# A change to a kernel

A Trainium2 kernel in raw Bass. Each change is traced through the code before it is run; then its result is given, and at the end why.

## The inputs

The reference program's inputs, by name, type and shape:

~~~text
x: float32 [128, 64, 128]
ctx_1024: float32 [128, 64, 128]
mask_BxSxS2_bf1: bool [128, 64, 64]
g_xattn: float32 [4]
g_ffn: float32 [4]
L0_xattn_Wq: float32 [128, 1024]
L0_xattn_Wk: float32 [128, 1024]
L0_xattn_Wv: float32 [128, 1024]
L0_xattn_Wo: float32 [1024, 128]
L0_ffn_W_sw: float32 [128, 8]
L0_ffn_b_sw: float32 [8]
L0_ffn_W1: float32 [8, 128, 512]
L0_ffn_b1: float32 [8, 512]
L0_ffn_W2: float32 [8, 512, 128]
L0_ffn_b2: float32 [8, 128]
L1_xattn_wq: float32 [128, 128]
L1_xattn_bq: float32 [128]
L1_xattn_wk: float32 [128, 128]
L1_xattn_bk: float32 [128]
L1_xattn_wv: float32 [128, 128]
L1_xattn_bv: float32 [128]
L1_xattn_wo: float32 [128, 128]
L1_xattn_bo: float32 [128]
L1_ffn_w1: float32 [512, 128]
L1_ffn_b1: float32 [512]
L1_ffn_w2: float32 [128, 512]
L1_ffn_b2: float32 [128]
L2_xattn_Wq: float32 [128, 128]
L2_xattn_bq: float32 [128]
L2_xattn_Wk: float32 [128, 128]
L2_xattn_bk: float32 [128]
L2_xattn_Wv: float32 [128, 128]
L2_xattn_bv: float32 [128]
L2_xattn_Wo: float32 [128, 128]
L2_xattn_bo: float32 [128]
L2_ffn_router_kernel_DE: float32 [128, 8]
L2_ffn_kernel_gating_EDF: float32 [8, 128, 256]
L2_ffn_kernel_up_EDF: float32 [8, 128, 256]
L2_ffn_kernel_down_EFD: float32 [8, 256, 128]
L3_xattn_Wq: float32 [128, 128]
L3_xattn_bq: float32 [128]
L3_xattn_Wk: float32 [128, 128]
L3_xattn_bk: float32 [128]
L3_xattn_Wv: float32 [128, 128]
L3_xattn_bv: float32 [128]
L3_xattn_Wo: float32 [128, 128]
L3_xattn_bo: float32 [128]
L3_ffn_Wg: float32 [128, 8]
L3_ffn_W1: float32 [8, 128, 512]
L3_ffn_b1: float32 [8, 512]
L3_ffn_W2: float32 [8, 512, 128]
L3_ffn_b2: float32 [8, 128]
~~~

## The kernel

This version passes the check below. Parts that the changes do not touch are left out, as marked.

~~~python
from contextlib import ExitStack
import numpy as np
import concourse.bass as bass
from concourse import mybir
P = 128
ALU = mybir.AluOpType
ACT = mybir.ActivationFunctionType
F32 = mybir.dt.float32
BF16 = mybir.dt.bfloat16
U8 = mybir.dt.uint8
I32 = mybir.dt.int32
U32 = mybir.dt.uint32
AX = mybir.AxisListType
BATCH, SEQ, D = 128, 64, 128
TOKENS = BATCH * SEQ
TILES = TOKENS // P
# ... lines 17 to 19 left out
FF = 512
FF2 = 256
SLOTS = 512
# ... lines 23 to 31 left out
C_IDENT, C_TRI, C_ONES, C_JMASK, C_ECOL, C_BLK, C_ITEM = 0, 128, 256, 384, 388, 396, 412
C_AMASK = C_ITEM + TOP2_TILES
C_TOKEN = C_AMASK + 8
C_COLS = C_TOKEN + TILES
R_X, R_XN, R_TOKEN, R_FIRST, R_LOGITS = 0, D, 2 * D, 2 * D + 1, 2 * D + 4
ROW = R_LOGITS + EXPERTS
# ... lines 38 to 54 left out
        self.eng, self.items, self.t, self.i, self.unroll, self.depth = eng, items, t, i, unroll, depth
        self.counts = {}
    def live(self, s):
        return self.i is not None or 0 <= self.t - s < self.items
    def par(self, s, buffers=2):
        return (self.t - s) % buffers
    def item(self, s):
        return self.t - s if self.i is None else self.i * self.unroll + (self.t - s)
    def done(self, s):
        if self.i is None:
            return max(0, min(self.t - s + 1, self.items))
        if s not in self.counts:
            self.counts[s] = self.eng.to_reg(self.i * self.unroll + (self.t - s + 1))
        return self.counts[s]
# ... lines 69 to 80 left out
def pipeline(eng, items, depth, emit, unroll=2):
    for t in range(items + depth - 1):
        emit(Step(eng, items, t))
def wait(eng, sem, count):
    if not (isinstance(count, int) and count <= 0):
        eng.wait_ge(sem, count)
class Phase:
# ... lines 88 to 94 stand in the diff
    def sb(self, name, shape, dt=F32):
        return self.ctx.enter_context(self.nc.sbuf_tensor(f"{self.name}_{name}", shape, dt))
    def ps(self, name, shape, dt=F32):
        return self.ctx.enter_context(self.nc.psum_tensor(f"{self.name}_{name}", shape, dt))
    def sem(self, name):
        self.held.append(self.nc.alloc_semaphore(f"{self.name}_{name}"))
        return self.held[-1]
    def sems(self, names):
        return [self.sem(n) for n in names.split()]
def load_inputs(nc, g, t):
    with ExitStack() as ctx:
# ... lines 106 to 112 stand in the diff
            sp.dma_start(gates_raw[:, 4:8], t["g_ffn"].partition_broadcast(P)).then_inc(gates_in, 16)
            sp.dma_start(g.const[:, :], t["consts"]).then_inc(loaded, 16)
# ... lines 115 to 128 left out
class Head:
    def __init__(self, ph, g, rows):
        self.g, self.rows = g, rows
        self.got = ph.sb("got", [P, 2, 2, 2, D])
        self.term = ph.sb("term", [P, 2, 2, D])
        self.arrived = [ph.sem(f"arrived{k}") for k in range(2)]
        self.terms_done, self.partly, self.combined = ph.sems("terms_done partly combined")
    def load(self, sp, t, s):
        for k in range(2):
            if t.live(s):
                wait(sp, self.terms_done, t.done(s + 2))
# ... lines 140 to 160 stand in the diff
    def __init__(self, ph, g, gate_col, tot=None):
        self.g, self.gate_col, self.tot = g, gate_col, tot
# ... lines 163 to 184 left out
        T, E, V = TILES, EXPERTS, nc.vector
# ... lines 186 to 188 left out
        done = [0]
# ... lines 190 to 255 left out
class Router:
    def __init__(self, ph, g, w, bias, kind, slots, tiles):
        self.g, self.w, self.bias, self.kind, self.slots, self.tiles = g, w, bias, kind, slots, tiles
# ... lines 259 to 270 left out
        self.chosen, self.before, self.of_batch = ph.sb("chosen", wide, BF16), ph.sb("before", [P, EXPERTS], BF16), ph.sb("of_batch", [P, EXPERTS])
        self.counts, self.ranked = ph.sb("counts", wide), ph.sb("ranked", wide)
        self.expert_base = ph.sb("expert_base", narrow)
        self.rank, self.slot, self.lost = (ph.sb(n, narrow) for n in ("rank", "slot", "lost"))
        (self.w_in, self.part, self.stats, self.eps, self.rstd_done, self.xn_done,
         self.chosen_done, self.put_done, self.chained, self.totalled) = ph.sems(
            "router_w_in tail_part tail_stats tail_eps tail_rstd_done tail_xn_done "
            "chosen_done put_done chained totalled")
# ... lines 279 to 285 stand in the diff
            sp.dma_start(self.bias_s[:, :], self.bias.partition_broadcast(P)).then_inc(self.w_in, 16)
    def prepare(self, nc, dve):
        g = self.g
        nc.vector.memset(self.chosen[:, :, :], 0.0)
        nc.vector.memset(self.before[:, :], 0.0)
        nc.vector.tensor_scalar(self.rev[:, :], g.const[:, C_ECOL:C_ECOL + EXPERTS], -1.0, float(EXPERTS), ALU.mult, ALU.add)
        nc.vector.tensor_scalar(self.base[:, :], g.const[:, C_ECOL:C_ECOL + EXPERTS], float(REGION), -1.0,
                                ALU.mult, ALU.add).then_inc(self.chained, 1)
        dve.wait_ge(self.chained, 1)
    def batch(self, t, s):
        return t.live(s) and (t.t - s) % self.nb == self.nb - 1
    def depth(self):
        return 5 + self.nb
# ... lines 299 to 358 left out
    def dve(self, nc, dve, t, s, updated, n_updated, read, n_read):
        g, k, V = self.g, self.tiles, nc.vector
# ... lines 361 to 425 left out
        if t.live(s + 1):
            wait(dve, self.rstd_done, n1)
            for tile in range(k):
                last = V.tensor_scalar(
                    g.xn[:, t.item(s + 1) * k + tile, :], g.x[:, t.item(s + 1) * k + tile, :],
                    self.mv[:, t.par(s + 1), tile, 0:1], self.rstd[:, t.par(s + 1), tile:tile + 1], ALU.subtract, ALU.mult)
            last.then_inc(self.xn_done, 1)
    def chain(self, count, name):
# ... lines 434 to 443 stand in the diff
def attention_split(nc, g, name, gate_col, wq, bq, wk, bk, wv, bv, wo, bo, kind, mask=None, head=None, stream=None, router=None, weights=None, out=None):
    ITEMS = TILES // 2
    SCALE = float(1.0 / np.sqrt(np.float32(8)))
    HIDE = float(2.0 ** 100)
    folded, stable = kind == "masked", kind == "stable"
    STAT, NORM, TURN, PROJ = 1, 2, 3, 4
    SCORE, PROB, OUT, STREAM = (5, 6, 7, 8) if stable else (5, 7, 8, 9)
    SLOTS_QK, SLOTS_CTX = 4, 8
    LAST = STREAM + 1
    with ExitStack() as ctx:
        ph = Phase(nc, ctx, name)
        head = head and Head(ph, g, head)
        tail = router and Router(ph, g, *router, 2)
        weigh = weights and Weigh(ph, g, weights)
        wq_s, wk_s, wv_s = ph.sb("wq", [P, D]), ph.sb("wk", [P, D]), ph.sb("wv", [P, D])
        wo_s = ph.sb("wo", [P, 2, D]) if folded else ph.sb("wo", [P, D])
        bq_s, bk_s, bq_scaled = ph.sb("bq", [P, 1]), ph.sb("bk", [P, 1]), ph.sb("bq_scaled", [P, 1])
        bk_masked = ph.sb("bk_masked", [P, 4])
        bv_s, bv_three, bo_s = ph.sb("bv", [P, 1]), ph.sb("bv_three", [P, 3]), ph.sb("bo", [1, D])
        bias, bias_rest = ph.sb("bias", [3, 2, D]), ph.sb("bias_rest", [3, 2, D])
        bias_part, bias_rows = ph.sb("bias_part", [3, 3, 2, D], BF16), ph.sb("bias_rows", [3, 2, D], BF16)
        minus_ones = ph.sb("minus_ones", [P, 64], BF16)
        ctx_t = ph.sb("ctx_t", [P, SLOTS_CTX, 256])
# ... lines 467 to 469 left out
        q_t, k_t = ph.sb("q_t", [P, SLOTS_QK, 256]), ph.sb("k_t", [P, SLOTS_QK, 256])
        q_m = ph.sb("q_m", [P, SLOTS_QK, 4, 256])
        k_m = None if stable else ph.sb("k_m", [P, SLOTS_QK, 4, 256])
        val = ph.sb("val", [P, 2, 2, 16, 2, 9])
# ... lines 474 to 477 left out
            split, top_d = ph.sb("split", [P, 4, 4, 8], BF16), ph.sb("top_d", [P, 2, 8, P], BF16)
# ... lines 479 to 481 left out
            mask_raw = ph.sb("mask_raw", [P, 2, TILES, 64], U8)
            hide = ph.sb("hide", [P, 2, TILES, 64], BF16)
        X, Z = ph.ps("X", [P, 4, 512]), ph.ps("Z", [P, 4, 512])
# ... lines 485 to 490 left out
        (weights_in, cleared, widened, bias_filled, bias_copied, bias_chained, ready, hidden, stats_part, stats_done, eps_done, rstd_done, xn_done, xv_filled, xv_drained, qk_filled, q_ready, qk_drained,
         scored, s_filled, top_done, hi_done, rest_done, mid_done, split_done, top_filled, diag_done, p_filled, relu_done, plus_done, log_done, prob_done, joined,
         o_filled, recip_done, o_drained, turned_filled, turned_drained, wo_filled, wo_drained, ranks_filled, ranks_drained) = ph.sems(
            "weights_in cleared widened bias_filled bias_copied bias_chained ready hidden stats_part stats_done eps_done rstd_done xn_done xv_filled xv_drained qk_filled q_ready qk_drained "
            "scored s_filled top_done hi_done rest_done mid_done split_done top_filled diag_done p_filled relu_done plus_done log_done prob_done joined "
            "o_filled recip_done o_drained turned_filled turned_drained wo_filled wo_drained ranks_filled ranks_drained")
        ctx_in = [ph.sem(f"ctx_in{k}") for k in range(SLOTS_CTX)]
# ... lines 498 to 504 stand in the diff
        T0 = STREAM
        DEPTH = LAST + 5 if tail else LAST
        XV_BEATS, TURNED_FROM = ITEMS + PROB - TURN, T0 + 2 if folded else OUT
        TURNED_BEATS = (ITEMS + (T0 + 2 if tail else OUT)) - TURNED_FROM
        RANKS_BEATS = ITEMS + 1
        def turns(t):
            return (not folded and t.live(OUT)) or (tail and t.live(T0 + 2))
        def ranks(t):
            return tail and (t.live(T0 + 3) or tail.batch(t, T0 + 4))
        def reused(t, s, slots):
# ... lines 515 to 520 stand in the diff
            sp.dma_start(bq_s[:, :], bq).then_inc(weights_in, 16)
            sp.dma_start(bk_s[:, :], bk).then_inc(weights_in, 16)
            if folded:
                sp.dma_start(bias[:, 0, :], bv.partition_broadcast(3)).then_inc(weights_in, 16)
                sp.dma_start(bias[:, 1, :], bo.partition_broadcast(3)).then_inc(weights_in, 16)
                for h in range(2):
                    sp.dma_start(wo_s[64 * h:64 * h + 64, :, :], wo).then_inc(weights_in, 16)
                for h in range(2):
                    sp.dma_start(mask_raw[:, h, :, :], mask[h]).then_inc(weights_in, 16)
            else:
                sp.dma_start(bv_s[:, :], bv.unsqueeze(1)).then_inc(weights_in, 16)
                sp.dma_start(bo_s[:, :], bo.unsqueeze(0)).then_inc(weights_in, 16)
# ... lines 533 to 560 stand in the diff
            if out is not None:
# ... lines 562 to 571 stand in the diff
                    tail.scatter(nc, pool, t, T0)
                if t.live(NORM):
                    wait(pool, stats_done, t.done(NORM))
                    nc.gpsimd.tensor_tensor(var_eps[:, t.par(NORM), :], mv[:, t.par(NORM), :, 1], g.eps[:, 0:2], ALU.add).then_inc(eps_done, 1)
                if tail:
                    tail.add_eps(nc, pool, t, T0 + 1)
                if t.live(NORM):
                    wait(pool, eps_done, t.done(NORM))
                    nc.gpsimd.tensor_tensor(rstd[:, t.par(NORM), :], var_eps[:, t.par(NORM), :], g.neg_half[:, 0:2],
                                            ALU.pow).then_inc(rstd_done, 1)
# ... lines 582 to 634 stand in the diff
                    xs = g.x[:, t.item(STREAM) * 2:t.item(STREAM) * 2 + 2, :]
                    V.scalar_tensor_tensor(xs, WO, g.gate[:, gate_col:gate_col + 1], xs,
                                           ALU.mult, ALU.add).then_inc(wo_drained, 1)
# ... lines 638 to 658 left out
            def step(t):
# ... lines 660 to 701 left out
                if t.live(PROB) and stable:
                    wait(dve, plus_done, 4 * t.done(PROB))
                    wait(dve, prob_done, t.done(PROB))
                    V.tensor_tensor(soft[:, t.par(PROB), :, :], soft[:, t.par(PROB), :, :], prob_t[:, t.par(PROB), :, :], ALU.add).then_inc(joined, 1)
                if t.live(NORM):
                    normalise(t)
                if not folded:
# ... lines 709 to 716 stand in the diff
        @block.scalar
        def _(act):
            if stable:
                nc.scalar.preload_act_table_set("natural_log_exp_and_others")
            def step(t):
# ... lines 722 to 757 left out
                if turns(t):
                    wait(act, turned_filled, beats(t.t, TURNED_FROM, TURNED_BEATS))
                    if not folded and t.live(OUT):
                        last = nc.scalar.copy(ctx_out_t[:, t.par(OUT), :, :, :].rearrange("p t b q -> p b t q"),
                                              TURNED[:, 0:256].rearrange("p (b t q) -> p b t q", b=2, t=2))
# ... lines 763 to 780 stand in the diff
            def bank_read(t, r):
                if stable:
                    wait(pe, plus_done, 4 * t.done(PROB) - 3 + r)
                else:
                    wait(pe, prob_done, 4 * t.done(PROB) - 3 + r)
            def step(t):
                wait(pe, xv_drained, beats(t.t - 1, TURN, XV_BEATS))
                wait(pe, o_drained, t.done(OUT + 1))
                if t.live(PROB):
                    slot = t.par(PROB, SLOTS_QK)
# ... lines 791 to 909 left out
            def stream_out(t):
                if t.live(STREAM):
# ... lines 912 to 917 left out
                    if folded:
                        for tile in range(2):
                            nc.tensor.matmul(WO[:, tile, :], ones_bf, bias_rows[:, 1, :], start=True, stop=False)
                        for c in range(2):
                            for b in range(2):
                                for tile in range(2):
                                    rows = slice(64 * tile, 64 * tile + 64)
                                    last = nc.tensor.matmul(WO[64 * b:64 * b + 64, tile, :], ctx_out[rows, t.par(STREAM), b, c:P:2],
                                                            wo_s[rows, c, :], start=False, stop=c == 1)
                    else:
                        nc.tensor.matmul(WO, ones_bf, bias_rows[:, 1, :].unsqueeze(1).broadcast_to([3, 2, D]), start=True, stop=False)
                        for tile in range(2):
# ... lines 930 to 937 stand in the diff
def attention_wide(nc, g, t_in, router, dropped, later):
    ITEMS, DEPTH = TILES, 8
    SCALE = 1.0 / 8.0
    with ExitStack() as ctx:
        ph = Phase(nc, ctx, "l0")
        tail = Router(ph, g, *router, 1)
        wq_s, wk_s = ph.sb("wq", [P, 8, P]), ph.sb("wk", [P, 8, P])
        wv_s, wo_s = ph.sb("wv", [P, 2, 512]), ph.sb("wo", [P, 2, 8, D])
        ctx_t = ph.sb("ctx_t", [P, 4, P])
# ... lines 947 to 949 left out
        q_t, k_t = ph.sb("q_t", [P, 2, 8, P]), ph.sb("k_t", [P, 2, 8, P])
        val = ph.sb("val", [P, 2, 2, 8, 64])
# ... lines 952 to 961 left out
        weights_in, ready, emptied, filled_first, filled_later, mix_done = ph.sems("weights_in ready emptied filled_first filled_later mix_done")
        mix_stored = [ph.sem(f"mix_stored{k}") for k in range(2)]
        UNROLL = tail.nb
        tail.slots_clear = (filled_first, 16 * FILLS)
        ctx_in = [ph.sem(f"ctx_in{k}") for k in range(4)]
# ... lines 967 to 970 left out
        NAMES = "k0 k1 q0 q1 pt0 pt1 v0 v1".split()
        BANK = dict(k0=0, k1=1, q0=2, q1=3, pt0=0, pt1=1, v0=2, v1=0)
        MISC = R[:, 3, :]
# ... lines 974 to 980 stand in the diff
            return t.eng.to_reg(t.i * 32 + 16 * ((t.t - s) // 4 + 1))
        @block.sync
        def _(sp):
            wo_v = t_in["L0_wo"].rearrange("(c p) d -> p c d", p=P)
            sp.dma_start(wq_s[:, :, :], t_in["L0_wq"].rearrange("d (c n) -> d c n", c=8)).then_inc(weights_in, 16)
# ... lines 986 to 992 left out
            def step(t):
                if t.live(2):
                    wait(sp, filled["v1"], t.done(6))
                    sp.dma_start(ctx_t[:, t.par(2, 4), :], g.ctx_t[:, bass.ds(t.item(2) * P, P)]).then_inc(ctx_in[t.par(2, 4)], 16)
                if t.t < FILLS:
                    sp.dma_start(slots_v[0][t.t], empty[:, :, 0:slots_v[0].shape[3]]).then_inc(filled_first, 16)
                elif t.t < 2 * FILLS:
                    sp.dma_start(slots_v[1][t.t - FILLS], empty[:, :, :]).then_inc(filled_later, 16)
                if t.live(11):
                    wait(sp, mix_done, t.done(11))
                    sp.dma_start(dropped[t.item(11) * P:t.item(11) * P + P], mixed[:, t.par(11), :]).then_inc(mix_stored[t.par(11)], 16)
# ... lines 1004 to 1008 left out
        def _(pool):
            def step(t):
                n0, n5 = t.done(0), t.done(5)
                if t.live(5):
                    wait(pool, recip_done, n5)
                    nc.gpsimd.tensor_tensor(prob[:, t.par(5, 4), :, :, :], prob[:, t.par(5, 4), :, :, :],
                                            recip[:, t.par(5), :, :].unsqueeze(3).broadcast_to([P, 8, 2, 64]), ALU.mult).then_inc(scaled, 1)
                if t.live(0):
                    wait(pool, stats_done, n0)
                    nc.gpsimd.tensor_tensor(var_eps[:, t.par(0):t.par(0) + 1], mv[:, t.par(0), 1:2], g.eps[:, 0:1],
                                            ALU.add).then_inc(eps_done, 1)
                    wait(pool, eps_done, n0)
                    nc.gpsimd.tensor_tensor(rstd[:, t.par(0):t.par(0) + 1], var_eps[:, t.par(0):t.par(0) + 1],
                                            g.neg_half[:, 0:1], ALU.pow).then_inc(rstd_done, 1)
# ... lines 1023 to 1030 stand in the diff
        def _(dve):
            nc.vector.memset(empty[:, :, :], 0.0).then_inc(emptied, 1)
            dve.wait_ge(emptied, 1)
            nc.vector.memset(empty[:, :, R_TOKEN:R_TOKEN + 1], NOWHERE).then_inc(emptied, 1)
            dve.wait_ge(weights_in, 96)
            nc.vector.tensor_copy(top[:, 0, 0:2], g.const[:, 0:2]).then_inc(ready, 1)
            tail.prepare(nc, dve)
            def step(t):
# ... lines 1039 to 1094 left out
            def step(t):
                n3, n4, n5, n6 = (t.done(s) for s in range(3, 7))
                def copy_out(name, count, out, scale=1.0):
                    wait(act, filled[name], count)
                    nc.scalar.activation(out, R[:, BANK[name], :].rearrange("p (c n) -> p c n", c=out.shape[1]), ACT.Copy,
                                         scale=scale).then_inc(drained[name], 1)
                if t.live(3):
                    copy_out("k0", n3, k_t[:, t.par(3), 0:4, :])
                    copy_out("q0", n3, q_t[:, t.par(3), 0:4, :], SCALE)
                    copy_out("q1", n3, q_t[:, t.par(3), 4:8, :], SCALE)
                if t.live(6):
                    copy_out("pt0", n6, prob_t[:, 0:4, :])
                    copy_out("pt1", n6, prob_t[:, 4:8, :])
                if t.live(5):
                    copy_out("v0", n5, val[:, t.par(5), 0, :, :])
                    copy_out("v1", n5, val[:, t.par(5), 1, :, :])
                if t.live(6):
                    wait(act, o_filled, n6)
                    for b in range(2):
                        rows = slice(64 * b, 64 * b + 64)
                        last = nc.scalar.copy(out_t[rows, t.par(6), :, b, :], O[rows, 0, :, :])
                    last.then_inc(o0_drained, 1)
                if t.live(4):
                    flat = prob[:, t.par(4, 4), :, :, :].rearrange("p h a k -> p (h a k)")
                    wait(act, s_drained, n4)
                    nc.scalar.activation(flat, flat, ACT.Exp).then_inc(prob_ready, 1)
# ... lines 1121 to 1123 left out
        def _(pe):
            def step(t):
# ... lines 1126 to 1185 left out
                if t.live(2) or t.live(7) or t.live(10) or t.live(11) or ranks_next:
# ... lines 1187 to 1205 left out
                    if ranks_next:
                        wait(pe, tail.chosen_done, t.batches(12, tail.nb))
                        last = tail.count(nc, pe, t, 8, MISC[:, 3 * P + 8:3 * P + 72])
# ... lines 1209 to 1215 stand in the diff
    FC = 2 if dynamic else 4
    C = ERF_C if kind == "gelu" else 1.0
# ... lines 1218 to 1223 stand in the diff
        b1_s, b1_scaled, b2_s = ph.sb("b1", [P, 2, 4]), ph.sb("b1_scaled", [P, 2, 4]), ph.sb("b2", [P, 2, D])
        hid = ph.sb("hid", [P, 2, FC, SLOTS])
        act_gate = ph.sb("act_gate", [P, FC, SLOTS])
# ... lines 1227 to 1230 left out
        X, Y, H = ph.ps("X", [P, 512]), ph.ps("Y", [P, 512]), ph.ps("H", [P, 4, 512])
# ... lines 1232 to 1235 left out
        h_filled = [ph.sem(f"h_filled{c}") for c in range(4)]
        h_drained = [ph.sem(f"h_drained{c}") for c in range(4)]
# ... lines 1238 to 1244 stand in the diff
        def x_landed(t, s):
            return 16 * ((t.t - s) // XS + 1) if t.t >= s else 0
        @block.sync
        def _(sp):
            def step(t):
# ... lines 1250 to 1286 left out
        def _(pool):
            def step(t):
                if t.live(4):
                    for k in range(SUB):
                        if k == 0:
                            wait(pool, y_drained, t.done(4))
# ... lines 1293 to 1298 stand in the diff
                pool.wait_ge(stored[k], 16 * SUB * ITEMS // 2)
        @block.vector
        def _(dve):
            V = nc.vector
            V.tensor_scalar(gate_c[:, :], gate, 1.0 / C, None, ALU.mult)
            V.memset(act_gate[:, :, :], 0.0).then_inc(go, 1)
            def step(t):
                n1, n2, n3 = t.done(1), t.done(2), t.done(3)
                bias_landed = t.landed(2, 2)
# ... lines 1308 to 1313 stand in the diff
                    wait(dve, summed, n3)
# ... lines 1315 to 1349 left out
                if t.live(3):
# ... lines 1351 to 1354 left out
                    else:
                        wait(dve, based, n3)
                        for k in range(SUB):
                            last = V.scalar_tensor_tensor(y[:, t.par(3), k, :], Y[:, P * k:P * k + P],
# ... lines 1359 to 1370 stand in the diff
        def _(act):
            def step(t):
                n2, n3 = t.done(2), t.done(3)
                if t.live(2):
                    if gated:
                        wait(act, shifted, n2)
                        nc.scalar.activation(soft[:, t.par(2, XS), :, :], soft[:, t.par(2, XS), :, :], ACT.Exp).then_inc(soft_ready, 1)
                    for c in range(FC):
                        wait(act, h_filled[c], n2)
                        if dynamic:
                            wait(act, h_drained[c + 2], n3)
                            nc.scalar.activation(act_gate[:, c, :], H[:, c, :], ACT.Silu).then_inc(gate_ready[c], 1)
                        else:
                            wait(act, b1_ready, n2)
                            nc.scalar.activation(hid[:, t.par(2), c, :], H[:, c, :], ACT.Gelu if kind == "gelu" else ACT.Relu,
                                                 bias=b1_scaled[:, t.par(2), c:c + 1], scale=C).then_inc(h_drained[c], 1)
# ... lines 1387 to 1424 left out
def bitlinear_ffn(nc, g, t_in):
    ITEMS, DEPTH, RING = TILES // 2, 12, 8
    gate_col = 5
    with ExitStack() as ctx:
        ph = Phase(nc, ctx, "bit")
        w_raw = [ph.sb("w1_raw", [P, FF]), ph.sb("w2_raw", [P, FF])]
        w_q = [ph.sb("w1_q", [P, FF], BF16), ph.sb("w2_q", [P, FF], BF16)]
        b1_s, b2_s = ph.sb("b1", [P, FF]), ph.sb("b2", [P, D])
# ... lines 1433 to 1436 left out
        xn, hid = ph.sb("xn", [P, 4, 2, D]), ph.sb("hid", [P, 4, 2, FF])
# ... lines 1438 to 1441 left out
        mult, deq = ph.sb("mult", [P, RING, 4]), ph.sb("deq", [P, RING, 4])
# ... lines 1443 to 1446 left out
        XT, H = ph.ps("XT", [P, 512]), ph.ps("H", [P, 2, FF])
        HT, Y, W = ph.ps("HT", [P, 8, P]), ph.ps("Y", [P, 512]), ph.ps("W", [P, 512])
        (weights_in, chained, w_summed, w_totalled, ready, stats_part, stats_done, xn_done, x_big, h_big, squared, means, widened,
         rooted, unit_part, unit_done, inverted, mult_done, scaled, x_rounded, xt_filled, xt_drained, h_filled, h_read,
         hid_done, h_ssq, h_rounded, ht_filled, ht_drained, y_filled, y_read, y_added) = ph.sems(
# ... lines 1452 to 1458 stand in the diff
            return max(0, min(t, ROOTS))
# ... lines 1460 to 1469 left out
        def _(pool):
            G_ = nc.gpsimd
            def step(t):
# ... lines 1473 to 1489 left out
                if t.t >= 3:
# ... lines 1491 to 1494 left out
                    G_.tensor_tensor(unit[:, :], big[:, t.t % 4, :], root[:, slot, 2:6], ALU.mult).then_inc(unit_part, 1)
# ... lines 1496 to 1498 left out
                    G_.tensor_tensor(inv[:, :], unit[:, :], neg_one[:, :], ALU.pow).then_inc(inverted, 1)
# ... lines 1500 to 1505 stand in the diff
        @block.vector
# ... lines 1507 to 1626 left out
            def step(t):
                if t.live(6):
                    wait(pe, xt_drained, t.done(6))
                    wait(pe, h_read, t.done(7))
                    for k in range(2):
                        last = nc.tensor.matmul(H[:, k, :], xq_t[:, t.par(6), k, :], w_q[0][:, :], start=True, stop=True)
                    last.then_inc(h_filled, 1)
                if t.live(5):
                    wait(pe, x_rounded, t.done(5))
                    for k in range(2):
                        last = nc.tensor.transpose(XT[:, P * k:P * k + P], x_round[:, t.par(5), k, :], ident)
                    last.then_inc(xt_filled, 1)
                if t.live(10):
                    wait(pe, h_rounded, t.done(10))
                    wait(pe, ht_drained, t.done(11))
                    for k in range(8):
                        last = nc.tensor.transpose(HT[:, k, :], h_round[:, t.par(10), k // 4, P * (k % 4):P * (k % 4) + P], ident)
                    last.then_inc(ht_filled, 1)
                if t.live(11):
                    if not t.live(10):
                        wait(pe, ht_drained, t.done(11))
                    if not t.live(6):
                        wait(pe, y_read, t.done(12))
                    for k in range(8):
                        last = nc.tensor.matmul(Y[:, P * (k // 4):P * (k // 4) + P], hq_t[:, t.par(11), k, :],
                                                w_q[1][:, P * (k % 4):P * (k % 4) + P], start=k % 4 == 0, stop=k % 4 == 3)
                    last.then_inc(y_filled, 1)
# ... lines 1654 to 1657 left out
def build(nc, t, out):
    with ExitStack() as ctx:
# ... lines 1660 to 1662 left out
        g.const = ctx.enter_context(nc.sbuf_tensor("const_table", [P, C_COLS], F32))
# ... lines 1664 to 1667 left out
        g.ctx_t = t["ctx_t"]
# ... lines 1669 to 1678 left out
        slots0, slots3 = dram("slots0", TOKENS, R_LOGITS), dram("slots3", TOKENS, ROW)
        g.slots = dram("slots2", EXPERTS * REGION, R_LOGITS - R_XN)
# ... lines 1681 to 1686 left out
        attention_split(nc, g, "l2", 2, t["L2_wq"], t["L2_bq"], t["L2_wk"], t["L2_bk"], t["L2_wv"], t["L2_bv"],
                         t["L2_wo"], t["L2_bo"], "masked", t["mask"], router=(t["F2_wg"], None, "top2", g.slots), weights=6)
# ... lines 1689 to 1695 stand in the diff
    m = a["mask_BxSxS2_bf1"].view(np.uint8)
# ... lines 1697 to 1738 left out
~~~

## The check

Each version is built for the chip and then run in the instruction-level simulator with its race detector on. The run must end, and the outputs must be finite and agree with the reference within bounds. A version can fail by a data race, a semaphore race, a deadlock, NaN or inf, wrong values, a read of memory that it has not written, or a refusal by the build. The simulator fills memory that was never written with NaN and refuses most reads of bytes that still belong to an earlier tile.

## Change 1, to the kernel above

~~~diff
--- before.py
+++ after.py
@@ -88,7 +88,11 @@
     def __init__(self, nc, ctx, name):
         self.nc, self.ctx, self.name = nc, ctx, name
         self.held = []
-        ctx.callback(self.clear)
+        self.old, Phase.left = Phase.left, self.held
+    left = []
+    def clear_old(self):
+        if self.old:
+            self.nc.clear_and_free_semaphores(self.old)
     def clear(self):
         self.nc.clear_and_free_semaphores(self.held)
         self.nc.all_engine_barrier()
@@ -106,7 +110,7 @@
         ph = Phase(nc, ctx, "setup")
         gates_raw = ph.sb("gates_raw", [P, 8])
         loaded, tanh_done, gates_in = ph.sems("loaded tanh_done gates_in")
-        block = ctx.enter_context(nc.Block())
+        block = ctx.enter_context(nc.Block(no_gpsimd_drain=True))
         @block.sync
         def _(sp):
             sp.dma_start(gates_raw[:, 0:4], t["g_xattn"].partition_broadcast(P)).then_inc(gates_in, 16)
@@ -140,21 +144,18 @@
                 first = k * TOKENS + t.item(s) * 2 * P
                 sp.dma_start(self.got[:, t.par(s), k, :, :], self.rows[first:first + 2 * P].rearrange("(t p) d -> p t d", p=P)).then_inc(
                     self.arrived[t.par(s)], 16)
-    def combine(self, nc, pool, t, s, ready, count):
+    def combine(self, nc, pool, t, s):
         g, par, n = self.g, t.par(s), t.done(s)
         tiles = slice(t.item(s) * 2, t.item(s) * 2 + 2)
         xs = g.x[:, tiles, :]
-        pool.wait_ge(ready, count)
         wait(pool, self.arrived[par], t.landed(s, 2))
         wait(pool, self.combined, t.done(s + 1))
         for k in range(2):
             last = nc.gpsimd.tensor_tensor(self.term[:, k, :, :], self.got[:, par, k, :, :], g.weight[k][:, tiles].unsqueeze(2).broadcast_to([P, 2, D]),
                                            ALU.mult)
         last.then_inc(self.terms_done, 1)
-        pool.wait_ge(ready, count)
         wait(pool, self.terms_done, n)
         nc.gpsimd.tensor_tensor(self.term[:, 0, :, :], self.term[:, 0, :, :], self.term[:, 1, :, :], ALU.add).then_inc(self.partly, 1)
-        pool.wait_ge(ready, count)
         wait(pool, self.partly, n)
         nc.gpsimd.tensor_tensor(xs, xs, self.term[:, 0, :, :], ALU.add).then_inc(self.combined, 1)
 class Weigh:
@@ -279,7 +280,8 @@
         self.sent = [ph.sem(f"sent{k}") for k in range(2)]
         self.slots_clear = None
         self.loads = 16 * (1 + (bias is not None))
-        self.ph, self.steps = ph, {}
+        links = {"first": (5, 6), "top2": (5, 12), "gated": (5, 5)}[kind]
+        self.steps = {(name, k): ph.sem(f"{name}{k}") for name, most in zip(("slots", "choice"), links) for k in range(1, most + 1)}
     def load(self, sp):
         sp.dma_start(self.w_s[:, :], self.w).then_inc(self.w_in, 16)
         if self.bias is not None:
@@ -434,10 +436,7 @@
         at = [0]
         def link():
             at[0] += 1
-            key = (name, at[0])
-            if key not in self.steps:
-                self.steps[key] = self.ph.sem(f"{name}{at[0]}")
-            return self.steps[key], count
+            return self.steps[name, at[0]], count
         return link
 def beats(t, first, n):
     return max(0, min(t - first + 1, n))
@@ -498,7 +497,7 @@
         q_masked = [ph.sem(f"q_masked{k}") for k in range(SLOTS_QK)]
         x_in = [ph.sem(f"x_in{k}") for k in range(8)] if stream is not None else None
         x_stored = ph.sem("x_stored")
-        block = ctx.enter_context(nc.Block())
+        block = ctx.enter_context(nc.Block(no_gpsimd_drain=True))
         ident = g.const[:, C_IDENT:C_IDENT + P]
         ones_bf = g.const_bf[0:3, C_ONES:C_ONES + P]
         LOADED = 16 * (8 + 3 * folded)
@@ -515,6 +514,29 @@
             return 16 * ((t.t - s) // slots + 1) if t.t >= s else 0
         @block.sync
         def _(sp):
+            def tokens(a, s, t):
+                return a[t.item(s) * 2 * P:t.item(s) * 2 * P + 2 * P].rearrange("(t p) d -> p t d", p=P)
+            def step(t):
+                if t.live(0) and x_in:
+                    sp.dma_start(g.x[:, t.item(0) * 2:t.item(0) * 2 + 2, :], tokens(stream, 0, t)).then_inc(x_in[t.par(0, 8)], 16)
+                if t.live(0) and head:
+                    head.load(sp, t, 0)
+                if t.live(2):
+                    wait(sp, xv_filled, beats(t.t - 10 + PROB, TURN, XV_BEATS) if t.t >= 10 else 0)
+                    slot = t.par(2, SLOTS_CTX)
+                    sp.dma_start(ctx_t[:, slot, :], g.ctx_t[:, t.item(2) * 256:t.item(2) * 256 + 256]).then_inc(ctx_in[slot], 16)
+                if t.live(PROJ):
+                    slot, before = t.par(PROJ, SLOTS_QK), PROJ + SLOTS_QK
+                    sp.wait_ge(cleared, 1)
+                    wait(sp, qk_drained if stable else q_ready, t.done(PROJ))
+                    wait(sp, p_filled, t.done(before))
+                    for j in range(4):
+                        sp.dma_start(q_m[j:P:4, slot, j, :], q_t[j:P:4, slot, :]).then_inc(q_masked[slot], 16)
+                if t.live(STREAM + 1) and out is not None:
+                    wait(sp, wo_drained, t.done(STREAM + 1))
+                    sp.dma_start(tokens(out, STREAM + 1, t), g.x[:, t.item(STREAM + 1) * 2:t.item(STREAM + 1) * 2 + 2, :]).then_inc(x_stored, 16)
+            for t in range(2):
+                step(Step(sp, ITEMS, t))
             sp.dma_start(wq_s[:, :], wq).then_inc(weights_in, 16)
             sp.dma_start(wk_s[:, :], wk).then_inc(weights_in, 16)
             sp.dma_start(wv_s[:, :], wv).then_inc(weights_in, 16)
@@ -533,28 +555,7 @@
                 sp.dma_start(wo_s[:, :], wo).then_inc(weights_in, 16)
             if tail:
                 tail.load(sp)
-            def tokens(a, s, t):
-                return a[t.item(s) * 2 * P:t.item(s) * 2 * P + 2 * P].rearrange("(t p) d -> p t d", p=P)
-            def step(t):
-                if t.live(0) and x_in:
-                    sp.dma_start(g.x[:, t.item(0) * 2:t.item(0) * 2 + 2, :], tokens(stream, 0, t)).then_inc(x_in[t.par(0, 8)], 16)
-                if t.live(0) and head:
-                    head.load(sp, t, 0)
-                if t.live(2):
-                    wait(sp, xv_filled, beats(t.t - 10 + PROB, TURN, XV_BEATS) if t.t >= 10 else 0)
-                    slot = t.par(2, SLOTS_CTX)
-                    sp.dma_start(ctx_t[:, slot, :], g.ctx_t[:, t.item(2) * 256:t.item(2) * 256 + 256]).then_inc(ctx_in[slot], 16)
-                if t.live(PROJ):
-                    slot, before = t.par(PROJ, SLOTS_QK), PROJ + SLOTS_QK
-                    sp.wait_ge(cleared, 1)
-                    wait(sp, qk_drained if stable else q_ready, t.done(PROJ))
-                    wait(sp, p_filled, t.done(before))
-                    for j in range(4):
-                        sp.dma_start(q_m[j:P:4, slot, j, :], q_t[j:P:4, slot, :]).then_inc(q_masked[slot], 16)
-                if t.live(STREAM + 1) and out is not None:
-                    wait(sp, wo_drained, t.done(STREAM + 1))
-                    sp.dma_start(tokens(out, STREAM + 1, t), g.x[:, t.item(STREAM + 1) * 2:t.item(STREAM + 1) * 2 + 2, :]).then_inc(x_stored, 16)
-            for t in range(ITEMS + STREAM + 1):
+            for t in range(2, ITEMS + STREAM + 1):
                 step(Step(sp, ITEMS, t))
             if weigh:
                 weigh.sync(sp)
@@ -562,10 +563,6 @@
                 sp.wait_ge(x_stored, 16 * ITEMS)
         @block.gpsimd
         def _(pool):
-            nc.gpsimd.memset(q_m[:, :, :, :], 0.0).then_inc(cleared, 1)
-            if folded:
-                pool.wait_ge(weights_in, LOADED)
-                nc.gpsimd.tensor_scalar(hide[:, 1, :, :], mask_raw[:, 1, :, :], HIDE, -HIDE, ALU.mult, ALU.add).then_inc(hidden, 1)
             def step(t):
                 if folded:
                     wait(pool, scored, t.done(SCORE))
@@ -582,53 +579,61 @@
                 if tail:
                     tail.root(nc, pool, t, T0 + 1)
                 if head and t.live(1):
-                    head.combine(nc, pool, t, 1, ready, 1)
+                    head.combine(nc, pool, t, 1)
                 if stable:
                     wait(pool, o_filled, t.done(OUT))
                     tail.scatter(nc, pool, t, T0)
-            pool.wait_ge(ready, 1)
-            if tail:
-                pool.wait_ge(tail.w_in, tail.loads)
-            pipeline(pool, ITEMS, T0 + tail.depth() if tail else NORM + 1, step)
+            def clear():
+                nc.gpsimd.memset(q_m[:, :, :, :], 0.0).then_inc(cleared, 1)
+                if folded:
+                    pool.wait_ge(weights_in, LOADED)
+                    nc.gpsimd.tensor_scalar(hide[:, 1, :, :], mask_raw[:, 1, :, :], HIDE, -HIDE, ALU.mult, ALU.add).then_inc(hidden, 1)
+            for t in range(ITEMS + (T0 + tail.depth() if tail else NORM + 1) - 1):
+                if t == 3:
+                    clear()
+                if t == 10:
+                    ph.clear_old()
+                step(Step(pool, ITEMS, t))
             if tail:
                 tail.finish(pool, ITEMS)
         @block.vector
         def _(dve):
             V = nc.vector
-            for b in range(2):
-                V.memset(val[64 * b:64 * b + 64, :, :, :, 1 - b, :], 0.0)
-                V.memset(val[64 * b:64 * b + 64, :, :, :, b, 8], 1.0)
-            if not stable:
-                V.memset(split[:, :, :, :], 0.0)
-                V.memset(minus_ones[:, :], -1.0)
-            dve.wait_ge(weights_in, LOADED)
-            V.tensor_scalar(bq_scaled[:, :], bq_s[:, :], SCALE, None, ALU.mult)
-            V.tensor_tensor(bk_masked[:, :], g.const[:, C_JMASK:C_JMASK + 4], bk_s[:, :].broadcast_to([P, 4]), ALU.mult)
-            if not folded:
-                V.tensor_copy(bv_three[:, :], bv_s[:, :].broadcast_to([P, 3])).then_inc(widened, 1)
-                dve.wait_ge(bias_filled, 1)
-                V.memset(bias[:, 0, :], 0.0)
-                V.tensor_copy(bias[:, 1, :], X[0:3, 1, 0:D]).then_inc(bias_copied, 1)
-                dve.wait_ge(bias_copied, 1)
-            V.tensor_copy(bias_part[:, 0, :, :], bias[:, :, :]).then_inc(bias_chained, 1)
-            dve.wait_ge(bias_chained, 1)
-            V.tensor_tensor(bias_rest[:, :, :], bias[:, :, :], bias_part[:, 0, :, :], ALU.subtract).then_inc(bias_chained, 1)
-            dve.wait_ge(bias_chained, 2)
-            V.tensor_copy(bias_part[:, 1, :, :], bias_rest[:, :, :]).then_inc(bias_chained, 1)
-            dve.wait_ge(bias_chained, 3)
-            V.tensor_tensor(bias_part[:, 2, :, :], bias_rest[:, :, :], bias_part[:, 1, :, :], ALU.subtract).then_inc(bias_chained, 1)
-            dve.wait_ge(bias_chained, 4)
-            V.tensor_scalar(bias[:, :, :], bias_part[:, 0, :, :], g.const[0:3, C_IDENT:C_IDENT + 1], None, ALU.mult).then_inc(bias_chained, 1)
-            dve.wait_ge(bias_chained, 5)
-            V.scalar_tensor_tensor(bias_rest[:, :, :], bias_part[:, 1, :, :], g.const[0:3, C_IDENT + 1:C_IDENT + 2], bias[:, :, :],
-                                   ALU.mult, ALU.add).then_inc(bias_chained, 1)
-            dve.wait_ge(bias_chained, 6)
-            V.scalar_tensor_tensor(bias_rows[:, :, :], bias_part[:, 2, :, :], g.const[0:3, C_IDENT + 2:C_IDENT + 3], bias_rest[:, :, :],
-                                   ALU.mult, ALU.add).then_inc(ready, 1)
-            if folded:
-                V.tensor_scalar(hide[:, 0, :, :], mask_raw[:, 0, :, :], HIDE, -HIDE, ALU.mult, ALU.add).then_inc(hidden, 1)
-            if tail:
-                tail.prepare(nc, dve)
+            def prepare():
+                for b in range(2):
+                    V.memset(val[64 * b:64 * b + 64, :, :, :, 1 - b, :], 0.0)
+                    V.memset(val[64 * b:64 * b + 64, :, :, :, b, 8], 1.0)
+                if not stable:
+                    V.memset(split[:, :, :, :], 0.0)
+                    V.memset(minus_ones[:, :], -1.0)
+                dve.wait_ge(weights_in, LOADED)
+                V.tensor_scalar(bq_scaled[:, :], bq_s[:, :], SCALE, None, ALU.mult)
+                V.tensor_tensor(bk_masked[:, :], g.const[:, C_JMASK:C_JMASK + 4], bk_s[:, :].broadcast_to([P, 4]), ALU.mult)
+                if not folded:
+                    V.tensor_copy(bv_three[:, :], bv_s[:, :].broadcast_to([P, 3])).then_inc(widened, 1)
+                    dve.wait_ge(bias_filled, 1)
+                    V.memset(bias[:, 0, :], 0.0)
+                    V.tensor_copy(bias[:, 1, :], X[0:3, 1, 0:D]).then_inc(bias_copied, 1)
+                    dve.wait_ge(bias_copied, 1)
+                V.tensor_copy(bias_part[:, 0, :, :], bias[:, :, :]).then_inc(bias_chained, 1)
+                dve.wait_ge(bias_chained, 1)
+                V.tensor_tensor(bias_rest[:, :, :], bias[:, :, :], bias_part[:, 0, :, :], ALU.subtract).then_inc(bias_chained, 1)
+                dve.wait_ge(bias_chained, 2)
+                V.tensor_copy(bias_part[:, 1, :, :], bias_rest[:, :, :]).then_inc(bias_chained, 1)
+                dve.wait_ge(bias_chained, 3)
+                V.tensor_tensor(bias_part[:, 2, :, :], bias_rest[:, :, :], bias_part[:, 1, :, :], ALU.subtract).then_inc(bias_chained, 1)
+                dve.wait_ge(bias_chained, 4)
+                V.tensor_scalar(bias[:, :, :], bias_part[:, 0, :, :], g.const[0:3, C_IDENT:C_IDENT + 1], None, ALU.mult).then_inc(bias_chained, 1)
+                dve.wait_ge(bias_chained, 5)
+                V.scalar_tensor_tensor(bias_rest[:, :, :], bias_part[:, 1, :, :], g.const[0:3, C_IDENT + 1:C_IDENT + 2], bias[:, :, :],
+                                       ALU.mult, ALU.add).then_inc(bias_chained, 1)
+                dve.wait_ge(bias_chained, 6)
+                V.scalar_tensor_tensor(bias_rows[:, :, :], bias_part[:, 2, :, :], g.const[0:3, C_IDENT + 2:C_IDENT + 3], bias_rest[:, :, :],
+                                       ALU.mult, ALU.add).then_inc(ready, 1)
+                if folded:
+                    V.tensor_scalar(hide[:, 0, :, :], mask_raw[:, 0, :, :], HIDE, -HIDE, ALU.mult, ALU.add).then_inc(hidden, 1)
+                if tail:
+                    tail.prepare(nc, dve)
             def update(t):
                 if t.live(STREAM):
                     wait(dve, wo_filled, t.done(STREAM))
@@ -709,8 +714,10 @@
                     statistics(t)
                 if tail:
                     tail.dve(nc, dve, t, T0, wo_drained, t.done(T0), ranks_drained, beats(t.t, T0 + 3, RANKS_BEATS))
-            dve.wait_ge(ready, 1)
             for t in range(ITEMS + DEPTH - 1):
+                if t == 3:
+                    prepare()
+                    dve.wait_ge(ready, 1)
                 step(Step(dve, ITEMS, t))
             if weigh:
                 weigh.vector(nc, dve, tail)
@@ -763,18 +770,20 @@
                     if tail and t.live(T0 + 2):
                         last = nc.scalar.copy(tail.xn_t[:, t.par(T0 + 2), :, :], TURNED[:, 256:512].rearrange("p (k n) -> p k n", n=P))
                     last.then_inc(turned_drained, 1)
-            act.wait_ge(ready, 1)
             for t in range(ITEMS + DEPTH - 1):
+                if t == 4:
+                    act.wait_ge(ready, 1)
                 step(Step(act, ITEMS, t))
             if weigh:
                 weigh.scalar(nc, act)
         @block.tensor
         def _(pe):
-            if not folded:
-                pe.wait_ge(weights_in, LOADED)
-                pe.wait_ge(widened, 1)
-                nc.tensor.matmul(X[0:3, 1, 0:D], bv_three[:, :], wo_s[:, :], start=True, stop=False)
-                nc.tensor.matmul(X[0:3, 1, 0:D], g.const[0:1, C_ONES:C_ONES + 3], bo_s[:, :], start=False, stop=True).then_inc(bias_filled, 1)
+            def bias_of_output():
+                if not folded:
+                    pe.wait_ge(weights_in, LOADED)
+                    pe.wait_ge(widened, 1)
+                    nc.tensor.matmul(X[0:3, 1, 0:D], bv_three[:, :], wo_s[:, :], start=True, stop=False)
+                    nc.tensor.matmul(X[0:3, 1, 0:D], g.const[0:1, C_ONES:C_ONES + 3], bo_s[:, :], start=False, stop=True).then_inc(bias_filled, 1)
             def scores_read(t):
                 if not stable:
                     wait(pe, top_done, t.done(SCORE))
@@ -930,8 +939,10 @@
                             last = nc.tensor.matmul(WO[:, tile, :], ctx_out_t[:, t.par(STREAM), tile, :, :].rearrange("p b q -> p (b q)"),
                                                     wo_s[:, :], start=False, stop=tile == 1)
                     last.then_inc(wo_filled, 1)
-            pe.wait_ge(ready, 1)
             for t in range(ITEMS + DEPTH - 1):
+                if t == 4:
+                    bias_of_output()
+                    pe.wait_ge(ready, 1)
                 step(Step(pe, ITEMS, t))
             if weigh:
                 weigh.tensor(nc, pe)
@@ -974,7 +985,7 @@
         filled = {n: ph.sem(n + "_filled") for n in NAMES}
         drained = {n: ph.sem(n + "_drained") for n in NAMES}
         ident = g.const[:, C_IDENT:C_IDENT + P]
-        block = ctx.enter_context(nc.Block())
+        block = ctx.enter_context(nc.Block(no_gpsimd_drain=True))
         def ctx_landed(t, s):
             if t.i is None:
                 return 16 * ((t.t - s) // 4 + 1) if t.t >= s else 0
@@ -1023,8 +1034,8 @@
                 tail.scatter(nc, pool, t, 8)
                 tail.add_eps(nc, pool, t, 8)
                 tail.root(nc, pool, t, 8)
+            ph.clear_old()
             pool.wait_ge(ready, 1)
-            pool.wait_ge(tail.w_in, tail.loads)
             pipeline(pool, ITEMS, 8 + tail.depth(), step, UNROLL)
             tail.finish(pool, ITEMS)
         @block.vector
@@ -1209,7 +1220,7 @@
                     last.then_inc(misc_filled, 1)
             pe.wait_ge(ready, 1)
             pipeline(pe, ITEMS, DEPTH + 5, step, UNROLL)
-def experts(nc, g, name, slots, rows, w1, b1, w2, b2, kind, gate_col):
+def experts(nc, g, name, slots, rows, w1, b1, w2, b2, kind, gate_col, last=False):
     dynamic, gated = kind == "silu", kind == "relu"
     ITEMS = TOP2_TILES if dynamic else SLOT_TILES
     DEPTH, XS = 5, 4
@@ -1218,6 +1229,8 @@
     XN, TOKEN, FIRST, LOGITS = (c - (R_XN if dynamic else 0) for c in (R_XN, R_TOKEN, R_FIRST, R_LOGITS))
     with ExitStack() as ctx:
         ph = Phase(nc, ctx, name)
+        if last:
+            ctx.callback(ph.clear)
         xs = ph.sb("xs", [P, XS, SUB, slots.shape[1]])
         xs_t = ph.sb("xs_t", [P, 2, SLOTS])
         w1_s, w2_s = ph.sb("w1", [P, 2, 4, P]), ph.sb("w2", [P, 2, FC, D])
@@ -1238,7 +1251,7 @@
         gate_ready = [ph.sem(f"gate_ready{c}") for c in range(2)]
         x_in = [ph.sem(f"x_in{k}") for k in range(XS)]
         w1_in, w2_in, stored = ([ph.sem(f"{n}{k}") for k in range(2)] for n in ("w1_in", "w2_in", "stored"))
-        block = ctx.enter_context(nc.Block())
+        block = ctx.enter_context(nc.Block(no_gpsimd_drain=not last))
         w1_v = w1.rearrange("e d (c f) -> e d c f", c=4)
         w2_v = w2.rearrange("e (c f) d -> e f c d", f=P)
         gate = g.gate[:, gate_col:gate_col + 1]
@@ -1293,6 +1306,7 @@
                         pool.indirect_dma_start(rows, bass.IndirectOffsetOnAxis(ap=idx[:, t.par(4, XS), k:k + 1], axis=0),
                                                 y[:, t.par(4), k, :], None, bounds_check=rows.shape[0] - 1, oob_is_err=False).then_inc(
                             stored[t.par(4)], 16)
+            ph.clear_old()
             pool.wait_ge(go, 1)
             pipeline(pool, ITEMS, DEPTH, step)
             for k in range(2):
@@ -1308,6 +1322,12 @@
                 out_bias_landed = t.landed(3, 2)
                 kept = t.landed(5, SUB)
                 b = t.par(1, XS)
+                if t.live(2) and dynamic:
+                    for c in range(FC):
+                        wait(dve, gate_ready[c], n2)
+                        wait(dve, h_filled[c + 2], n2)
+                        V.tensor_tensor(hid[:, t.par(2), c, :], act_gate[:, c, :], H[:, c + 2, :], ALU.mult).then_inc(
+                            h_drained[c + 2], 1)
                 if t.live(3) and gated:
                     wait(dve, soft_ready, n3)
                     V.tensor_reduce(by[:, t.par(3), :], soft[:, t.par(3, XS), :, :], AX.X, ALU.add).then_inc(summed, 1)
@@ -1359,12 +1379,6 @@
                                                           by[:, t.par(3), k:k + 1] if gated else gate_c[:, :], y[:, t.par(3), k, :],
                                                           ALU.mult, ALU.add)
                         last.then_inc(y_drained, 1)
-                if t.live(2) and dynamic:
-                    for c in range(FC):
-                        wait(dve, gate_ready[c], n2)
-                        wait(dve, h_filled[c + 2], n2)
-                        V.tensor_tensor(hid[:, t.par(2), c, :], act_gate[:, c, :], H[:, c + 2, :], ALU.mult).then_inc(
-                            h_drained[c + 2], 1)
             dve.wait_ge(go, 1)
             pipeline(dve, ITEMS, DEPTH, step)
         @block.scalar
@@ -1452,7 +1466,7 @@
             "weights_in chained w_summed w_totalled ready stats_part stats_done xn_done x_big h_big squared means widened "
             "rooted unit_part unit_done inverted mult_done scaled x_rounded xt_filled xt_drained h_filled h_read "
             "hid_done h_ssq h_rounded ht_filled ht_drained y_filled y_read y_added")
-        block = ctx.enter_context(nc.Block())
+        block = ctx.enter_context(nc.Block(no_gpsimd_drain=True))
         V = nc.vector
         ROOTS, SCALES = ITEMS + 8 - 1, ITEMS + 8 - 3
         def roots(t):
@@ -1500,6 +1514,7 @@
                     pool.wait_ge(inverted, scales(t.t))
                     G_.tensor_tensor(mult[:, slot, :], root[:, slot, 2:6], inv[:, :], ALU.mult).then_inc(mult_done, 1)
                     G_.tensor_tensor(deq[:, slot, :], unit[:, :], w_scale[:, :, :].rearrange("p n k -> p (n k)"), ALU.mult).then_inc(scaled, 1)
+            ph.clear_old()
             pool.wait_ge(ready, 1)
             for t in range(1, ITEMS + 8):
                 step(Step(pool, ITEMS, t))
@@ -1689,7 +1704,7 @@
         experts(nc, g, "experts2", g.slots, rows2, t["F2_w1"], None, t["F2_w2"], None, "silu", 6)
         attention_split(nc, g, "l3", 3, t["L3_wq"], t["L3_bq"], t["L3_wk"], t["L3_bk"], t["L3_wv"], t["L3_bv"],
                          t["L3_wo"], t["L3_bo"], "stable", head=rows2, router=(t["F3_wg"], None, "gated", slots3), out=out)
-        experts(nc, g, "experts3", slots3, out, t["F3_w1"], t["F3_b1"], t["F3_w2"], t["F3_b2"], "relu", 7)
+        experts(nc, g, "experts3", slots3, out, t["F3_w1"], t["F3_b1"], t["F3_w2"], t["F3_b2"], "relu", 7, last=True)
 def lay_out(a):
     o = {"x": a["x"].reshape(TOKENS, D), "ctx_t": a["ctx_1024"].reshape(TOKENS, D).T,
          "g_xattn": a["g_xattn"], "g_ffn": a["g_ffn"], "consts": constants()}
~~~

### Trace

1. Hunks in order.
- `Phase`: the end-of-phase `clear` callback is replaced by `clear_old`, which clears the previous phase's list `Phase.left`.
- Setup, split, wide, experts and bitlinear: `nc.Block(no_gpsimd_drain=True)`; experts uses `not last`.
- `Head.combine`: three `ready` waits dropped.
- `Router`: `steps` semaphores allocated up front instead of lazily.
- Split SP: steps 0 and 1 are issued before the weight DMAs.
- Split pool: `clear()` at t=3, `clear_old` at t=10, waits on `ready` and `tail.w_in` removed.
- Split DVE: `prepare()` and its `ready` wait at t=3. ACT: `ready` at t=4. PE: `bias_of_output()` and `ready` at t=4.
- Wide: `clear_old` added, `w_in` wait removed.
- Experts: `last`, `clear_old`, and the `dynamic` hid product moved to an earlier place in the DVE step.
- Bitlinear: `clear_old`.

2. Deferred clear. `self.old, Phase.left = Phase.left, self.held` keeps the list object, so later `ph.sem` appends are in it. Setup gets `[]`. The wide phase clears setup's list, each later printed phase class clears its predecessor's, and the last experts call clears its own by `ctx.callback(ph.clear)`. Can a clear meet a wait of the old phase? In the passing code `clear` came straight after the block with a barrier only behind it, so the block's end already had to order the clear after every engine's waits. The new clear is later still. A freed index can be allocated again only by phase n+2, whose start lies behind the end of the block that holds the clear.

3. Semaphore count. There are 256 per core. Split holds 42 in its big list, 8 `ctx_in`, 4 `q_masked`, 1 `x_stored`, up to 8 `x_in`, and with a top2 tail 10 plus 2 plus 17 links, plus `weigh`: near 95. Experts holds a few tens; bitlinear 32 named. Two neighbouring phases stay under the 256 on the core, of which some are reserved. This also explains the up-front `steps`: nothing is allocated after `clear_old` frees within the same build of a phase. The link maxima (5, 6), (5, 12), (5, 5) depend on chains in lines left out.

4. Missing GpSimd drain. Could a Pool write outlive its block? Split, where it has a tail, ends in `tail.finish`; experts ends in `pool.wait_ge(stored[k], ...)`; the printed tensor ops increment `rstd_done`, `combined` and `scaled`, which later stages need. `partly` is waited on by the pool itself, `cleared` by SP. The final phase keeps the drain.

5. Early split steps. DVE t=0..2 runs STAT (t=1, item 0) and NORM (t=2, item 0). Pool at t=2 waits `stats_done` 1, `eps_done` 1, and reads `g.eps` and `g.neg_half`, which belong to the setup phase. `head.combine` at t=1 reads `got` behind `arrived[par]`, and `g.weight` from an earlier phase. The dropped `ready` waits covered none of these bytes: `prepare` writes `val`, `split`, `minus_ones`, the bias tiles, `hide` and tail state. Between the Pool's own instructions the `terms_done` and `partly` waits remain, as the Trainium skill requires between Pool instructions on different cores.

6. Circular wait at t=3/4? DVE at t=3 enters `prepare`, waits `weights_in` (SP issued those DMAs before its step 2), increments `widened`, then waits `bias_filled`. PE increments `bias_filled` at its t=4, after step 3. PE step 3: `xv_drained` target is beats(2, 3, n)=0, `o_drained` 0, and TURN for item 0 needs `xn_done` of NORM, which DVE issued at t=2. So PE reaches t=4, sees `widened`, writes the bias matmuls, and waits `ready`. DVE proceeds. No cycle.

7. Does the bias matmul into `X[0:3, 1, 0:D]` hit a bank that TURN item 0 filled and nobody has drained? PE's wait for beat 3's drain, beats(3)=1, stands in step 4, after `bias_of_output`. The bank map of TURN is in lines left out; `X` has four banks and only TURN has run, QK starting at PROJ=4. No printed line places TURN's output in bank 1. This stays an open but unsupported suspicion.

8. SP and `q_m`. SP at t=4 waits `cleared` 1; Pool gives it at t=3, before its own step 3. For `folded`, Pool waits `weights_in` 176 there, already issued. `ctx_t` for item 0 is loaded at SP t=2. Output bytes `x_stored` are unchanged. ACT's use of `bq_scaled` and `bk` belongs to PROJ=4, behind `ready` at t=4.

9. `w_in`. SP loads `w_s` and `bias_s` in `tail.load`. The Pool's `pool.wait_ge(tail.w_in, tail.loads)` goes in both attention forms. Pool itself reads neither buffer in the printed lines; the readers are PE (logits) and DVE (bias), in lines 299-358 and 361-425 left out. If they leaned only on the chain Pool wait, `root`, `rstd_done`, xn, transposed copy, then logits would read `w_s` with no wait on `w_in` before it. If they wait on `w_in` themselves, the removed wait was surplus. The deciding lines are not printed; `combine` shows that this code did carry surplus Pool waits.

10. Pool clear at t=10: split's Pool loop has 32 items and more in every call, at least ITEMS+NORM=34 trips, so it is reached.

11. Experts reorder. At DVE step t the product for item t-2 now runs before the y work for item t-3. It waits `gate_ready[c]` n2 and `h_filled[c+2]` n2. Write-after-read on `hid[t.par(2)]`: the slot's old item is t-4, read by the Y matmuls. DVE at step t-1 already waited for that Y before its drain, and PE matmuls complete in program order by the Trainium skill, so `h_filled` of item t-2 in step t also follows them. ACT's gate for item t-2 needs `h_drained[c+2]` of item t-3, given at DVE step t-1. Y of t-3 needs `hid` from step t-1 and the Y bank drained in step t-1. X of item t-2 drained in step t-1 as stage 1. No new cycle shows in the printed lines.

12. Reuse of `Phase.left` by a second build: setup would take stale handles as `old` but never calls `clear_old`. Harmless.

13. Weighing. Printed lines close the deferred clears, the t=3/t=4 handshake, the DVE reorder and the Pool drains. The riskiest change is the removal of the `w_in` wait, which no printed line closes; next is bank 1 of `X` at t=4. Neither is followed to a failure. The forecast is a pass, with a data race over `w_s` as the main alternative.

Verdict before the run: it passes the check (chance of passing: 64 in 100).

### Result

The version passed the check. It also gave the right result on a Trainium2 chip.

## Why change 1 passed

A near version deadlocked:

~~~text
DeadlockException: Deadlock detected!
simulate(): machine quiescent with 22 timeline(s) still parked — deadlock:
  core 0 I-34509: parked on SemWait { wait: SyncWait { sync_type: semaphore, id: 105, ant_name: Some("l3_terms_done"), wait_mode: sem_ge_imm, wait_value: Some(1), wait_reg: None }, receive_overhead_ns: 0 }
  core 0 I-34972: parked on SemWait { wait: SyncWait { sync_type: semaphore, id: 136, ant_name: Some("l3_ready"), wait_mode: sem_ge_imm, wait_value: Some(1), wait_reg: None }, receive_overhead_ns: 8 }
[cut]
~~~

From that version to this one:

~~~diff
--- before.py
+++ after.py
@@ -145,9 +145,8 @@
                 sp.dma_start(self.got[:, t.par(s), k, :, :], self.rows[first:first + 2 * P].rearrange("(t p) d -> p t d", p=P)).then_inc(
                     self.arrived[t.par(s)], 16)
-    def combine(self, nc, pool, t, s, ready, count):
+    def combine(self, nc, pool, t, s):
         g, par, n = self.g, t.par(s), t.done(s)
         tiles = slice(t.item(s) * 2, t.item(s) * 2 + 2)
         xs = g.x[:, tiles, :]
-        pool.wait_ge(ready, count)
         wait(pool, self.arrived[par], t.landed(s, 2))
         wait(pool, self.combined, t.done(s + 1))
@@ -156,8 +155,6 @@
                                            ALU.mult)
         last.then_inc(self.terms_done, 1)
-        pool.wait_ge(ready, count)
         wait(pool, self.terms_done, n)
         nc.gpsimd.tensor_tensor(self.term[:, 0, :, :], self.term[:, 0, :, :], self.term[:, 1, :, :], ALU.add).then_inc(self.partly, 1)
-        pool.wait_ge(ready, count)
         wait(pool, self.partly, n)
         nc.gpsimd.tensor_tensor(xs, xs, self.term[:, 0, :, :], ALU.add).then_inc(self.combined, 1)
@@ -583,5 +580,5 @@
                     tail.root(nc, pool, t, T0 + 1)
                 if head and t.live(1):
-                    head.combine(nc, pool, t, 1, ready, 1)
+                    head.combine(nc, pool, t, 1)
                 if stable:
                     wait(pool, o_filled, t.done(OUT))
~~~

The easiest place to break is the order of `ready` against the pipeline. `prepare()` now raises `ready` only when the DVE loop reaches `if t == 3:`, after DVE steps 0 to 2. Pool step 1 runs `head.combine`, which adds into `g.x`. Pool step 2 raises `rstd_done` for item 0, which the left-out `normalise` of DVE step 2 presumably needs.

What keeps it right is that `combine` no longer holds `pool.wait_ge(ready, count)`. It waits only on `arrived`, `combined`, `terms_done` and `partly`, none of which depends on `prepare`.

The near version kept that wait. Pool would stop in step 1, DVE would stop before step 3 (likely on `combined` or `rstd_done`, in left-out lines), and `ready` would never rise. The message fits: a wait on `l3_ready` for 1, likely the Pool's or ACT's (PE in l3 meets `pe.wait_ge(widened, 1)` first, which `prepare()` also raises), and a wait on `l3_terms_done` for 1. The latter is likely SP step 2, where `wait(sp, self.terms_done, t.done(s + 2))` asks for 2 - 2 + 1 = 1 and Pool has not multiplied. In the kernel before the change, `ready` was raised ahead of all steps, so the same waits were harmless.

The rule comes from the code: a wait must not precede, on its engine, work that the signal's producer needs first.

The trace in hindsight. The forecast was right. Step 5 rightly found that the dropped `ready` waits protected none of the bytes in `combine`; step 6 found no cycle at t=3 and t=4 but left the head out, so neither step saw that keeping those waits would deadlock.

Step 5 is false in "as the Trainium skill requires between Pool instructions on different cores": the skill asks this where a core reads partitions another core wrote, while these operands share the same partitions.

Steps 7 and 9 rested on left-out lines; the pass settles both for the simulator, and the chip result was right. Steps 3, 4, 6 and 11 also leaned on left-out lines (link counts, later waits, the xn waits, PE order), so step 13's "Printed lines close" claims too much.

To carry over. When setup that raises a semaphore moves inside a pipelined loop, list every wait on it in earlier steps of all engines, helper methods included, and check that none blocks work the raising engine needs before it gets there.
